# Cross attention: the two PSUM turn banks exchanged between the halves of the query projection, with the PE waits around them rearranged

A Trainium2 kernel in raw Bass, reviewed for correctness before it was run.

## The reference

~~~python
import numpy as np
import jax
import jax.numpy as jnp
def _softmax(x, axis=-1):
    return jax.nn.softmax(x, axis=axis)
def _gelu(x):
    return jax.nn.gelu(x, approximate=True)
def _silu(x):
    return jax.nn.silu(x)
def _sigmoid(x):
    return jax.nn.sigmoid(x)
def _layernorm(x, axis=-1, eps=1e-05):
    m = jnp.mean(x, axis=axis, keepdims=True)
    v = jnp.var(x, axis=axis, keepdims=True)
    return (x - m) / jnp.sqrt(v + eps)
def _scatter_add(tgt, idx, src, axis=0):
    return tgt.at[idx].add(src)
def _segment_sum(src, seg, n):
    return jax.ops.segment_sum(src, seg, n)
kernel_name = 'mk_pixart_seq_d1_seqx_r4_4d4d7d'
def setup_inputs(seed: int=0):
    np.random.seed(seed)
    _w = jnp.asarray
    def _rec_inputs():
        import jax
        import jax.numpy as jnp
        _rk = jax.random.key(seed)
        x = -0.0005207 + 1.001 * jax.random.normal(jax.random.fold_in(_rk, 1), (4, 1024, 256), jnp.float32)
        _lenS = 1024 - jax.random.randint(jax.random.fold_in(_rk, 7), (4,), 0, max(1, 1024 // 4) + 1, jnp.int32)
        _lenS2 = 77 - jax.random.randint(jax.random.fold_in(_rk, 8), (4,), 0, max(1, 77 // 4) + 1, jnp.int32)
        cond_1024 = 0.000887014 + 1.03683 * jax.random.normal(jax.random.fold_in(_rk, 11), (4, 256), jnp.float32)
        _ctx_768P = jax.random.normal(jax.random.fold_in(_rk, 12), (4, 16, 192), jnp.float32)
        _ctx_768c = jax.random.dirichlet(jax.random.fold_in(_rk, 512), 0.3 * jnp.ones((16,), jnp.float32), (4, 77))
        _ctx_768t = jnp.einsum('bsk,bkd->bsd', _ctx_768c, _ctx_768P)
        _ctx_768t = _ctx_768t * jax.lax.rsqrt(jnp.mean(jnp.square(_ctx_768t)) + 1e-12) * 0.953939
        ctx_768 = 0.000599585 + 1.00006 * (_ctx_768t + 0.3 * jax.random.normal(jax.random.fold_in(_rk, 612), (4, 77, 192), jnp.float32))
        return (x, cond_1024, ctx_768)
    x, cond_1024, ctx_768 = _rec_inputs()
    def _L0_xcond_setup():
        import jax, jax.numpy as jnp
        import numpy as np
        B, N, M = (2, 256, 128)
        D, H, DH = (256, 16, 64)
        MID = H * DH
        DC = 192
        MULT = 4
        EPS = 1e-05
        def _ln(x, w, b):
            mu = jnp.mean(x, -1, keepdims=True)
            var = jnp.mean((x - mu) ** 2, -1, keepdims=True)
            return (x - mu) * jax.lax.rsqrt(var + EPS) * w + b
        def _sincos(n, d):
            inv = 1.0 / 10000.0 ** (jnp.arange(0, d, 2, dtype=jnp.float32) / d)
            ang = jnp.arange(n, dtype=jnp.float32)[:, None] * inv[None, :]
            return (jnp.sin(ang), jnp.cos(ang))
        def _rope(x, sin, cos):
            s = sin[None, None]
            c = cos[None, None]
            xe = x[..., ::2]
            xo = x[..., 1::2]
            re = xe * c - xo * s
            ro = xe * s + xo * c
            return jnp.stack((re, ro), axis=-1).reshape(x.shape)
        def _heads(t):
            b, n, _ = t.shape
            return t.reshape(b, n, H, DH).transpose(0, 2, 1, 3)
        def _attn(xq, ctx, wq, wkv, wo, bo):
            q = _heads(xq @ wq)
            k, v = jnp.split(ctx @ wkv, 2, axis=-1)
            k = _heads(k)
            v = _heads(v)
            sq, cq = _sincos(q.shape[2], DH)
            sk, ck = _sincos(k.shape[2], DH)
            q = _rope(q, sq, cq)
            k = _rope(k, sk, ck)
            sim = jnp.einsum('bhnd,bhmd->bhnm', q, k) * DH ** (-0.5)
            a = jax.nn.softmax(sim, axis=-1)
            o = jnp.einsum('bhnm,bhmd->bhnd', a, v)
            o = o.transpose(0, 2, 1, 3).reshape(xq.shape[0], xq.shape[1], MID)
            return o @ wo + bo
        def _adaln(x, c, lw, lb, gw, gb, bw, bb):
            g = (c @ gw + gb)[:, None, :]
            bt = (c @ bw + bb)[:, None, :]
            return _ln(x, lw, lb) * (1.0 + g) + bt
        ks = jax.random.split(jax.random.key(seed), 24)
        s = 0.02
        inp = {'x': jax.random.normal(ks[0], (B, N, D), jnp.float32), 'cond': jax.random.normal(ks[1], (B, D), jnp.float32), 'context': jax.random.normal(ks[2], (B, M, DC), jnp.float32), 'ln1_w': jnp.ones((D,), jnp.float32), 'ln1_b': jnp.zeros((D,), jnp.float32), 'g1_w': jax.random.normal(ks[3], (D, D), jnp.float32) * s, 'g1_b': jnp.zeros((D,), jnp.float32), 'b1_w': jax.random.normal(ks[4], (D, D), jnp.float32) * s, 'b1_b': jnp.zeros((D,), jnp.float32), 'ln2_w': jnp.ones((D,), jnp.float32), 'ln2_b': jnp.zeros((D,), jnp.float32), 'g2_w': jax.random.normal(ks[5], (D, D), jnp.float32) * s, 'g2_b': jnp.zeros((D,), jnp.float32), 'b2_w': jax.random.normal(ks[6], (D, D), jnp.float32) * s, 'b2_b': jnp.zeros((D,), jnp.float32), 'sa_wq': jax.random.normal(ks[7], (D, MID), jnp.float32) * s, 'sa_wkv': jax.random.normal(ks[8], (D, 2 * MID), jnp.float32) * s, 'sa_wo': jax.random.normal(ks[9], (MID, D), jnp.float32) * s, 'sa_bo': jnp.zeros((D,), jnp.float32), 'ca_lnc_w': jnp.ones((DC,), jnp.float32), 'ca_lnc_b': jnp.zeros((DC,), jnp.float32), 'ca_wq': jax.random.normal(ks[10], (D, MID), jnp.float32) * s, 'ca_wkv': jax.random.normal(ks[11], (DC, 2 * MID), jnp.float32) * s, 'ca_wo': jax.random.normal(ks[12], (MID, D), jnp.float32) * s, 'ca_bo': jnp.zeros((D,), jnp.float32), 'ff_w1': jax.random.normal(ks[13], (D, MULT * D), jnp.float32) * s, 'ff_b1': jnp.zeros((MULT * D,), jnp.float32), 'ff_w2': jax.random.normal(ks[14], (MULT * D, D), jnp.float32) * s, 'ff_b2': jnp.zeros((D,), jnp.float32)}
        return inp
    _L0_xcond_all = _L0_xcond_setup()
    _L0_xcond_in = {k: v for k, v in _L0_xcond_all.items() if k in ('ln1_w', 'ln1_b', 'g1_w', 'g1_b', 'b1_w', 'b1_b', 'ln2_w', 'ln2_b', 'g2_w', 'g2_b', 'b2_w', 'b2_b', 'sa_wq', 'sa_wkv', 'sa_wo', 'sa_bo', 'ca_lnc_w', 'ca_lnc_b', 'ca_wq', 'ca_wkv', 'ca_wo', 'ca_bo', 'ff_w1', 'ff_b1', 'ff_w2', 'ff_b2')}
    del _L0_xcond_all
    return {'x': x, 'cond_1024': cond_1024, 'ctx_768': ctx_768, 'L0_xcond_ln1_w': _L0_xcond_in['ln1_w'], 'L0_xcond_ln1_b': _L0_xcond_in['ln1_b'], 'L0_xcond_g1_w': _L0_xcond_in['g1_w'], 'L0_xcond_g1_b': _L0_xcond_in['g1_b'], 'L0_xcond_b1_w': _L0_xcond_in['b1_w'], 'L0_xcond_b1_b': _L0_xcond_in['b1_b'], 'L0_xcond_ln2_w': _L0_xcond_in['ln2_w'], 'L0_xcond_ln2_b': _L0_xcond_in['ln2_b'], 'L0_xcond_g2_w': _L0_xcond_in['g2_w'], 'L0_xcond_g2_b': _L0_xcond_in['g2_b'], 'L0_xcond_b2_w': _L0_xcond_in['b2_w'], 'L0_xcond_b2_b': _L0_xcond_in['b2_b'], 'L0_xcond_sa_wq': _L0_xcond_in['sa_wq'], 'L0_xcond_sa_wkv': _L0_xcond_in['sa_wkv'], 'L0_xcond_sa_wo': _L0_xcond_in['sa_wo'], 'L0_xcond_sa_bo': _L0_xcond_in['sa_bo'], 'L0_xcond_ca_lnc_w': _L0_xcond_in['ca_lnc_w'], 'L0_xcond_ca_lnc_b': _L0_xcond_in['ca_lnc_b'], 'L0_xcond_ca_wq': _L0_xcond_in['ca_wq'], 'L0_xcond_ca_wkv': _L0_xcond_in['ca_wkv'], 'L0_xcond_ca_wo': _L0_xcond_in['ca_wo'], 'L0_xcond_ca_bo': _L0_xcond_in['ca_bo'], 'L0_xcond_ff_w1': _L0_xcond_in['ff_w1'], 'L0_xcond_ff_b1': _L0_xcond_in['ff_b1'], 'L0_xcond_ff_w2': _L0_xcond_in['ff_w2'], 'L0_xcond_ff_b2': _L0_xcond_in['ff_b2']}
def reference(x, cond_1024, ctx_768, L0_xcond_ln1_w, L0_xcond_ln1_b, L0_xcond_g1_w, L0_xcond_g1_b, L0_xcond_b1_w, L0_xcond_b1_b, L0_xcond_ln2_w, L0_xcond_ln2_b, L0_xcond_g2_w, L0_xcond_g2_b, L0_xcond_b2_w, L0_xcond_b2_b, L0_xcond_sa_wq, L0_xcond_sa_wkv, L0_xcond_sa_wo, L0_xcond_sa_bo, L0_xcond_ca_lnc_w, L0_xcond_ca_lnc_b, L0_xcond_ca_wq, L0_xcond_ca_wkv, L0_xcond_ca_wo, L0_xcond_ca_bo, L0_xcond_ff_w1, L0_xcond_ff_b1, L0_xcond_ff_w2, L0_xcond_ff_b2):
    import jax
    import jax.numpy as jnp
    def _L0_xcond_ref(x, cond, context, ln1_w, ln1_b, g1_w, g1_b, b1_w, b1_b, ln2_w, ln2_b, g2_w, g2_b, b2_w, b2_b, sa_wq, sa_wkv, sa_wo, sa_bo, ca_lnc_w, ca_lnc_b, ca_wq, ca_wkv, ca_wo, ca_bo, ff_w1, ff_b1, ff_w2, ff_b2):
        import jax, jax.numpy as jnp
        import numpy as np
        B, N, M = (2, 256, 128)
        D, H, DH = (256, 16, 64)
        MID = H * DH
        DC = 192
        MULT = 4
        EPS = 1e-05
        def _ln(x, w, b):
            mu = jnp.mean(x, -1, keepdims=True)
            var = jnp.mean((x - mu) ** 2, -1, keepdims=True)
            return (x - mu) * jax.lax.rsqrt(var + EPS) * w + b
        def _sincos(n, d):
            inv = 1.0 / 10000.0 ** (jnp.arange(0, d, 2, dtype=jnp.float32) / d)
            ang = jnp.arange(n, dtype=jnp.float32)[:, None] * inv[None, :]
            return (jnp.sin(ang), jnp.cos(ang))
        def _rope(x, sin, cos):
            s = sin[None, None]
            c = cos[None, None]
            xe = x[..., ::2]
            xo = x[..., 1::2]
            re = xe * c - xo * s
            ro = xe * s + xo * c
            return jnp.stack((re, ro), axis=-1).reshape(x.shape)
        def _heads(t):
            b, n, _ = t.shape
            return t.reshape(b, n, H, DH).transpose(0, 2, 1, 3)
        def _attn(xq, ctx, wq, wkv, wo, bo):
            q = _heads(xq @ wq)
            k, v = jnp.split(ctx @ wkv, 2, axis=-1)
            k = _heads(k)
            v = _heads(v)
            sq, cq = _sincos(q.shape[2], DH)
            sk, ck = _sincos(k.shape[2], DH)
            q = _rope(q, sq, cq)
            k = _rope(k, sk, ck)
            sim = jnp.einsum('bhnd,bhmd->bhnm', q, k) * DH ** (-0.5)
            a = jax.nn.softmax(sim, axis=-1)
            o = jnp.einsum('bhnm,bhmd->bhnd', a, v)
            o = o.transpose(0, 2, 1, 3).reshape(xq.shape[0], xq.shape[1], MID)
            return o @ wo + bo
        def _adaln(x, c, lw, lb, gw, gb, bw, bb):
            g = (c @ gw + gb)[:, None, :]
            bt = (c @ bw + bb)[:, None, :]
            return _ln(x, lw, lb) * (1.0 + g) + bt
        attn_in = _adaln(x, cond, ln1_w, ln1_b, g1_w, g1_b, b1_w, b1_b)
        x = _attn(attn_in, attn_in, sa_wq, sa_wkv, sa_wo, sa_bo) + x
        cross_in = _adaln(x, cond, ln1_w, ln1_b, g1_w, g1_b, b1_w, b1_b)
        ctx_n = _ln(context, ca_lnc_w, ca_lnc_b)
        x = _attn(cross_in, ctx_n, ca_wq, ca_wkv, ca_wo, ca_bo) + x
        ffn_in = _adaln(x, cond, ln2_w, ln2_b, g2_w, g2_b, b2_w, b2_b)
        h = jax.nn.gelu(ffn_in @ ff_w1 + ff_b1, approximate=False)
        x = h @ ff_w2 + ff_b2 + x
        return x
    x = _L0_xcond_ref(x, cond_1024, ctx_768, L0_xcond_ln1_w, L0_xcond_ln1_b, L0_xcond_g1_w, L0_xcond_g1_b, L0_xcond_b1_w, L0_xcond_b1_b, L0_xcond_ln2_w, L0_xcond_ln2_b, L0_xcond_g2_w, L0_xcond_g2_b, L0_xcond_b2_w, L0_xcond_b2_b, L0_xcond_sa_wq, L0_xcond_sa_wkv, L0_xcond_sa_wo, L0_xcond_sa_bo, L0_xcond_ca_lnc_w, L0_xcond_ca_lnc_b, L0_xcond_ca_wq, L0_xcond_ca_wkv, L0_xcond_ca_wo, L0_xcond_ca_bo, L0_xcond_ff_w1, L0_xcond_ff_b1, L0_xcond_ff_w2, L0_xcond_ff_b2)
    return x
_drawn_inputs = setup_inputs
def setup_inputs(seed=0):
    import zlib
    import numpy as np
    out = dict(_drawn_inputs(seed))
    spreads = {'L0_xcond_ln1_w': (1.0, 0.6),
     'L0_xcond_ln1_b': (0.0, 0.384),
     'L0_xcond_g1_b': (0.0, 0.8),
     'L0_xcond_b1_b': (0.0, 0.358),
     'L0_xcond_ln2_w': (1.0, 0.6),
     'L0_xcond_ln2_b': (0.0, 0.618),
     'L0_xcond_g2_b': (0.0, 0.694),
     'L0_xcond_b2_b': (0.0, 0.764),
     'L0_xcond_sa_bo': (0.0, 0.1),
     'L0_xcond_ca_lnc_w': (1.0, 0.6),
     'L0_xcond_ca_lnc_b': (0.0, 0.531),
     'L0_xcond_ca_bo': (0.0, 0.1),
     'L0_xcond_ff_b1': (0.0, 0.273),
     'L0_xcond_ff_b2': (0.0, 0.1)}
    factors = {'L0_xcond_g1_w': 7.962, 'L0_xcond_sa_wq': 8.0, 'L0_xcond_ca_wq': 8.0}
    for name, (base, spread) in spreads.items():
        noise = np.random.default_rng([zlib.crc32(name.encode()), seed]).standard_normal(out[name].shape)
        drawn = base * np.exp(spread * noise) if base else spread * noise
        out[name] = jnp.asarray(drawn.astype(out[name].dtype))
    for name, factor in factors.items():
        out[name] = (out[name] * factor).astype(out[name].dtype)
    return out
~~~

## The kernel before

This version passed the check below.

Parts that the change does not touch are left out, as marked.

~~~python
from contextlib import ExitStack
import numpy as np
import concourse.bass as bass
from concourse import mybir
F32 = mybir.dt.float32
F16 = mybir.dt.float16
ALU = mybir.AluOpType
ACT = mybir.ActivationFunctionType
AX_X = mybir.AxisListType.X
P = 128
B, N, D = 4, 1024, 256
M, DC = 77, 192
H, DH = 16, 64
MID = H * DH
HID = 4 * D
PAIRS = H // 2
TT = N // P
KD = D // P
KM = MID // P
HALF = N // 2
DH2 = 2 * DH
EPS = 1e-5
WS = 64.0
MS = 64.0
# ... lines 25 to 28 left out
def prepare(nc, tag, consts, x_src, cond, norm, weights, xT_hi, xT_lo, context=None):
    lnw, lnb, gw, gb, bw, bb = norm
    with ExitStack() as ctx:
        def sb(name, shape, dt=F32):
            return ctx.enter_context(nc.sbuf_tensor(f"{tag}_{name}", shape, dt))
        sems = []
        ctx.callback(clear_semaphores, nc, sems)
        def sem(name):
            sems.append(nc.alloc_semaphore(f"{tag}_{name}"))
# ... lines 38 to 56 left out
        ps_gate = ctx.enter_context(nc.psum_tensor(f"{tag}_gate", [P, 2, KD, B], F32))
        ps_t = [ctx.enter_context(nc.psum_tensor(f"{tag}_t{i}", [P, HALF], F32)) for i in range(4)]
# ... lines 59 to 73 left out
        VARIANCE, STEPS = 3, 8
        first_w = [0, 0] + [len(weights) * n // (B - 1) for n in range(1, B)]
        if context is not None:
# ... lines 77 to 84 left out
            ps_c = [ctx.enter_context(nc.psum_tensor(f"{tag}_c{k}", [P, HALF], F32)) for k in range(2)]
# ... lines 86 to 120 left out
        def _(act):
# ... lines 122 to 135 left out
            for b in range(B):
                if b + 2 < B:
                    deviations(b + 2)
                for n in range(4):
                    k, h = n // 2, n % 2
                    act.wait_ge(s_xn, 4 * b + n + 1)
                    act.activation(xT_hi[:, b, k, h * HALF:(h + 1) * HALF], xn[:, n, :], ACT.Copy).then_inc(s_hi, 1)
                if b + 2 < B:
                    normalise(b + 2)
                if context is not None and b == 2:
                    deviations(B)
                if context is not None and b == 3:
                    for k, rows, src in c_parts:
                        act.wait_ge(s_ct, k + 1)
                        act.activation(cT_hi[0:rows, :, k, :], src.rearrange("p (b m) -> p b m", m=M),
                                       ACT.Copy).then_inc(s_chi, 1)
                if b == 1:
                    act.wait_ge(s_w, 16 * len(weights))
                for src, w_hi, _, n in ((*w, n) for n, w in enumerate(weights) if first_w[b] <= n < first_w[b + 1]):
                    rows = min(P, src.shape[0])
                    act.activation(w_hi[0:rows], staged[0:rows, n, :], ACT.Copy, scale=WS).then_inc(s_whi, 1)
        @block.tensor
        def _(pe):
# ... lines 159 to 280 left out
def pair_at(j):
    if isinstance(j, int):
        return j // PAIRS % B, bass.ds(j % PAIRS * P, P)
    return (j >> 3) & (B - 1), bass.ds((j & (PAIRS - 1)) * P, P)
def split_product(pe, out, k_tiles, lhs, rhs, lhs_at, rhs_at, start=True, stop=True):
    terms = [(k, a, b) for k in k_tiles for a, b in ((0, 0), (1, 0), (0, 1))]
    for i, (k, a, b) in enumerate(terms):
# ... lines 288 to 307 left out
def self_attention(nc, consts, x_src, x_dst, bo, xT, wq, wk, wv, wo):
    NK = N // P
    G = B * PAIRS
    ropeC, ropeS, ones32 = consts["ropeC"], consts["ropeS"], consts["ones32"]
    K_AT, Q_AT = (0, 1), (4, 5)
    V_FIRST, V_SECOND = NK - 1, 2
    Y_AT = {1: (0,), 2: (1,), 3: (2, 3), 4: (4,), 5: (5,), 6: (6, 7)}
    with ExitStack() as ctx:
        def sb(name, shape, dt=F32):
            return ctx.enter_context(nc.sbuf_tensor(f"sa_{name}", shape, dt))
        def ps(name, shape):
            return ctx.enter_context(nc.psum_tensor(f"sa_{name}", shape, F32))
        def sem(name):
            return ctx.enter_context(nc.semaphore(f"sa_{name}"))
# ... lines 322 to 386 left out
        scratch = nc.dram_tensor("sa_scratch", (4, HALF), F32, kind="Internal").ap()
# ... lines 388 to 422 left out
        def _(sp):
            def swap(j, i):
                sp.wait_ge(s_kq_r[i], 2 * j + 2)
                sp.dma_start(swp[0:P:2, i, :], raw[1:P:2, i, :]).then_inc(s_swap[i], 16)
                sp.dma_start(swp[1:P:2, i, :], raw[0:P:2, i, :]).then_inc(s_swap[i], 16)
            def line(j):
                sp.wait_ge(s_mt_r, j + 1)
                for x in range(2):
                    sp.dma_start(m_line[DH * x:DH * x + 1, :], m_rows[TT * x:TT * x + TT, :]).then_inc(s_line, 16)
            def gather_sums(g):
                sp.wait_ge(s_sum_r, g + 1)
                for n in range(4):
                    sp.dma_start(few[32 * n:32 * n + 32, :], sums[32 * n:32 * n + 1, :]).then_inc(s_few, 16)
# ... lines 436 to 481 left out
        def _(pool):
            for i in (1, 0):
                pool.wait_ge(s_hi[i], 1)
                pool.tensor_tensor(lo[:, 0, i, :], raw[:, i, :], hi[:, 0, i, :], ALU.subtract).then_inc(s_lo[i], 1)
            pool.wait_ge(s_bo, 32)
            for g in range(G):
# ... lines 488 to 493 left out
        def _(pe):
            def project(j, i, c):
                b, pair = j // PAIRS, j % PAIRS
                cols = slice(pair * P, (pair + 1) * P)
                split_product(pe, projected(j, i, c), range(KD), (wk, wq)[i], xT, lambda k: (slice(None), k, cols),
                              lambda k: (slice(None), b, k, half(c))).then_inc(s_kq[i], 1)
            def project_v(j, c):
                b, pair = j // PAIRS, j % PAIRS
# ... lines 502 to 592 left out
            maxima_free(0, TT - 1, 2)
            pe.transpose(turn[1][0:2 * TT, 0:P], mx[:, 0, :], ident[:, :]).then_inc(s_mt, 1)
            project_v(0, 0)
            pe.wait_ge(s_kq_r[0], 4)
            for c in range(2):
                project(2, 1, c)
            for g in range(G):
                j = g + 1
                for kt in range(NK):
                    if j < G:
                        if kt == 0:
                            pe.wait_ge(s_kd, j + 1)
                            pe.wait_ge(s_hi[0], j + 1)
                            pe.wait_ge(s_hi[1], j + 1)
                            pe.wait_ge(s_mt_r, g + 1)
                            if g == 0:
                                pe.wait_ge(s_v_r, 1)
                        else:
# ... lines 611 to 617 left out
                            if kt == 1 and g >= 1:
                                pe.wait_ge(s_sum_r, g)
                            for b, t in y_tiles(g, kt - 1):
                                pe.wait_ge(s_yr, TT * b + t + 1)
# ... lines 622 to 656 left out
                    if kt == V_FIRST and j < G:
                        maxima_free(j, kt, 2)
                        pe.transpose(turn[1][0:2 * TT, 0:P], mx[:, j % 2, :], ident[:, :]).then_inc(s_mt, 1)
                        pe.wait_ge(s_p, score_count(g, kt, 0))
                        project_v(j, 0)
# ... lines 662 to 667 left out
            for t in range(TT):
                if t == 5:
                    pe.wait_ge(s_sum_r, G)
                if t == 6:
                    pe.wait_ge(s_oev, 2 * G)
# ... lines 673 to 677 left out
        def _(act):
            def evacuate_kq(j, i, c):
# ... lines 680 to 682 left out
                act.activation(raw[:, i, half(c)], projected(j, i, c), ACT.Copy,
                               scale=1.0 / WS).then_inc(s_kq_r[i], 1)
            def evacuate_v(j, c):
                act.wait_ge(s_v, 2 * j + c + 1)
                act.activation(v_pair[:, 4 * c:4 * c + 4, :], v_bank(j, c).rearrange("p (a b) -> p a b", b=P),
                               ACT.Copy, scale=1.0 / WS).then_inc(s_v_r, 1)
            def high(j, i):
                act.wait_ge(s_rot[i], j + 1)
                act.activation(hi[:, j % 3, i, :], raw[:, i, :], ACT.Copy).then_inc(s_hi[i], 1)
            def rises(j, t):
                act.wait_ge(s_diff, TT * j + t + 1)
                act.activation(rise_of(j, t), max_banks(j, t), ACT.Relu).then_inc(s_rise, 1)
            def row(j):
                act.wait_ge(s_mt, j + 1)
                act.activation(m_rows[:], turn[1][0:2 * TT, 0:P], ACT.Copy, scale=-1.0 / MS).then_inc(s_mt_r, 1)
            def exponentials(g, kt, c):
                act.wait_ge(s_st, score_count(g, kt, c))
# ... lines 700 to 703 left out
                act.activation(probs[:, kt % 2, c, :], ps_s[c][:, :], ACT.Exp,
                               scale=float(DH) ** -0.5).then_inc(s_p, 1)
            def evacuate_o(g, c):
                act.wait_ge(s_pv, 2 * NK * (g + 1) - 1 + c)
                if g >= 1:
                    act.wait_ge(s_ot, 2 * (g - 1) + c + 1)
                act.activation(o_pair[:, half(c)], ps_o[:, half(c)], ACT.Copy).then_inc(s_oev, 1)
            def evacuate_sums(g):
                act.wait_ge(s_sum, g + 1)
                if g >= 1:
                    act.wait_ge(s_few, 64 * g)
                act.activation(sums[:], turn[1], ACT.Copy).then_inc(s_sum_r, 1)
            for i in range(2):
                for c in range(2):
# ... lines 718 to 766 left out
        def _(dve):
            def multiply(j, i):
                dve.wait_ge(s_swap[i], 32 * (j + 1))
                dve.tensor_tensor(raw[:, i, :], raw[:, i, :], ropeC[:, :], ALU.mult).then_inc(s_mul[i], 1)
                dve.tensor_tensor(swp[:, i, :], swp[:, i, :], ropeS[:, :], ALU.mult).then_inc(s_mul[i], 1)
            def rotated(j, i):
                dve.wait_ge(s_mul[i], 2 * (j + 1))
                dve.tensor_tensor(raw[:, i, :], raw[:, i, :], swp[:, i, :], ALU.add).then_inc(s_rot[i], 1)
                if i == 0:
                    dve.wait_ge(s_rot[0], j + 1)
                    dve.tensor_tensor(kd[:, j % 2, :], raw[:, 0, HALF:N], raw[:, 0, 0:HALF],
                                      ALU.subtract).then_inc(s_kd, 1)
            def low(j, i):
                dve.wait_ge(s_hi[i], j + 1)
                dve.tensor_tensor(lo[:, j % 3, i, :], raw[:, i, :], hi[:, j % 3, i, :],
                                  ALU.subtract).then_inc(s_lo[i], 1)
            def maxima(j, t):
                dve.wait_ge(s_base, TT * j + t + 1)
                for x in range(2):
                    at = x * TT + t
                    larger = rise_of(j, t)[:, half(x)]
                    dve.tensor_tensor_reduce(out=larger, in0=max_banks(j, t)[:, half(x)], in1=larger, scale=1.0,
                                             scalar=-3.0e38, op0=ALU.add, op1=ALU.max,
                                             accum_out=mx[:, j % 2, at:at + 1]).then_inc(s_max, 1)
# ... lines 791 to 815 left out
            def residual(b, t):
                dve.wait_ge(s_y, TT * b + t + 1)
                dve.scalar_tensor_tensor(out=xr[:, t, :], in0=y_bank(b, t), scalar=1.0 / WS, in1=xr[:, t, :],
                                         op0=ALU.mult, op1=ALU.add).then_inc(s_yr, 1)
            dve.memset(m_line[:], 0.0).then_inc(s_init, 1)
# ... lines 821 to 881 left out
def project_context(nc, consts, cT, wk, wv, hi, lo, v_all):
    ropeC, ropeS = consts["ropeC"], consts["ropeS"]
    PH = PAIRS // 2
    with ExitStack() as ctx:
        def sb(name, shape, dt=F32):
            return ctx.enter_context(nc.sbuf_tensor(f"cv_{name}", shape, dt))
        sems = []
        ctx.callback(clear_semaphores, nc, sems)
        def sem(name):
            sems.append(nc.alloc_semaphore(f"cv_{name}"))
            return sems[-1]
        raw = sb("raw", [P, PAIRS, B, M])
        swp = sb("swp", [P, PAIRS, B, M])
        rot = sb("rot", [P, PAIRS, B, M])
        banks = [ctx.enter_context(nc.psum_tensor(f"cv_bank{i}", [P, HALF], F32)) for i in range(8)]
# ... lines 897 to 910 left out
        def _(sp):
            for n in range(2):
                sp.wait_ge(s_k_r, PH * (n + 1))
                sp.dma_start(swp[0:P:2, half(n)], raw[1:P:2, half(n)]).then_inc(s_swap[n], 16)
                sp.dma_start(swp[1:P:2, half(n)], raw[0:P:2, half(n)]).then_inc(s_swap[n], 16)
            for n in range(2):
                sp.wait_ge(s_swap[n], 32)
        @block.tensor
        def _(pe):
            for pair in range(PAIRS):
                split_product(pe, banks[pair][:, 0:B * M].rearrange("p (b m) -> p b m", m=M), range(KD), wk, cT,
                              lambda k: (slice(None), k, slice(pair * P, (pair + 1) * P)),
                              lambda k: (slice(None), slice(None), k, slice(0, M))).then_inc(s_k_w, 1)
            for n in range(2 * B):
                b, cs = n // 2, slice(n % 2 * HALF, (n % 2 + 1) * HALF)
                pe.wait_ge(s_k_r, n + 1)
                split_product(pe, banks[n][0:M, :], range(KD), cT, wv, lambda k: (slice(None), b, k, slice(0, M)),
                              lambda k: (slice(None), k, cs)).then_inc(s_v_w, 1)
        @block.scalar
        def _(act):
            for pair in range(PAIRS):
                act.wait_ge(s_k_w, pair + 1)
                act.activation(raw[:, pair], banks[pair][:, 0:B * M].rearrange("p (b m) -> p b m", m=M), ACT.Copy,
                               scale=1.0 / WS).then_inc(s_k_r, 1)
            for n in range(2 * B):
                act.wait_ge(s_v_w, n + 1)
                act.activation(v_all[:, n // 2, n % 2 * HALF:(n % 2 + 1) * HALF], banks[n][0:M, :], ACT.Copy,
                               scale=1.0 / WS).then_inc(s_v_r, 1)
                if n in (1, 5):
                    i = n // 4
                    act.wait_ge(s_rot, i + 1)
                    act.activation(hi[:, half(i)], rot[:, half(i)], ACT.Copy).then_inc(s_hi, 1)
        @block.vector
        def _(dve):
# ... lines 945 to 948 left out
            for n in range(2):
                dve.wait_ge(s_k_r, PH * (n + 1))
                dve.tensor_tensor(rows(rot, n), rows(raw, n), table(ropeC), ALU.mult).then_inc(s_cos, 1)
            for n in range(2):
                dve.wait_ge(s_swap[n], 32)
# ... lines 954 to 960 left out
def cross_attention(nc, consts, x_src, x_dst, bo, xT, k_hi, k_lo, v_all, wq, wo):
    G = B * PAIRS
    ropeC, ropeS, ones32 = consts["ropeC"], consts["ropeS"], consts["ones32"]
    with ExitStack() as ctx:
        def sb(name, shape, dt=F32):
            return ctx.enter_context(nc.sbuf_tensor(f"ca_{name}", shape, dt))
        def ps(name, shape):
            return ctx.enter_context(nc.psum_tensor(f"ca_{name}", shape, F32))
        def sem(name):
            return ctx.enter_context(nc.semaphore(f"ca_{name}"))
        hi = sb("hi", [P, 3, N], F16)
        lo = sb("lo", [P, 3, N], F16)
        raw = sb("raw", [P, 2, N])
        swp = sb("swp", [P, N])
        probs = sb("probs", [M, 2, N])
# ... lines 976 to 990 left out
        ps_t = ps("ps_t", [P, N])
        turn = [ps_t[:, 0:HALF], ps_t[:, HALF:N]]
        s_init = sem("s_init")
        s_bo = sem("s_bo")
# ... lines 995 to 997 left out
        s_q = sem("s_q")
        s_q_r = sem("s_q_r")
        s_swap = sem("s_swap")
        s_mul = sem("s_mul")
# ... lines 1002 to 1006 left out
        s_mt = sem("s_mt")
        s_mt_r = sem("s_mt_r")
        s_line = sem("s_line")
        s_st = sem("s_st")
# ... lines 1011 to 1013 left out
        s_sum = sem("s_sum")
        s_sum_r = sem("s_sum_r")
        s_few = sem("s_few")
        s_rec = sem("s_rec")
# ... lines 1018 to 1026 left out
        scratch = nc.dram_tensor("ca_scratch", (4, HALF), F32, kind="Internal").ap()
# ... lines 1028 to 1035 left out
        def y_bank(n):
            if n < TT * (B - 1):
                later = n - output_tile(G)
                return (turn[0] if later <= 0 else ps_s[:, 1, :] if later == 1 else turn[1])[:, 0:D]
            t = n % TT
            return (ps_s[:, t // 2, t % 2 * HALF:t % 2 * HALF + D] if t < 4 else turn[t - 4][:, 0:D] if t < 6 else
                    ps_o[:, (t - 6) * HALF:(t - 6) * HALF + D])
        @block.sync
        def _(sp):
            def swap(j):
                sp.wait_ge(s_q_r, 2 * j + 2)
                if j >= 1:
                    sp.wait_ge(s_rot, j)
                sp.dma_start(swp[0:P:2, :], raw[1:P:2, j % 2, :]).then_inc(s_swap, 16)
                sp.dma_start(swp[1:P:2, :], raw[0:P:2, j % 2, :]).then_inc(s_swap, 16)
            def line(j):
                sp.wait_ge(s_mt_r, j + 1)
                sp.dma_start(m_line[0:P:32, :], m_rows[:]).then_inc(s_line, 16)
            def gather_sums(g):
                sp.wait_ge(s_sum_r, g + 1)
                if g >= 1:
                    sp.wait_ge(s_scr, 16 * g)
# ... lines 1058 to 1080 left out
            swap(1)
            for g in range(G):
                if g + 2 < G:
                    swap(g + 2)
                line(g)
                n = output_tile(g - 1)
                if n is not None:
                    if n >= 2:
                        load(n - 2 + TT)
                    store(n)
                if g >= 2:
                    spread_inverses(g - 2)
                if g >= 1:
                    gather_sums(g - 1)
            spread_inverses(G - 2)
            gather_sums(G - 1)
            spread_inverses(G - 1)
            for n in range(output_tile(G - 1), TT * (B - 1)):
                load(n - 2 + TT)
                store(n)
            for n in range(TT * (B - 1) - 2, TT * (B - 1)):
                load(n + TT)
            for n in range(TT * (B - 1), TT * B):
                store(n)
            for n in range(2):
                sp.wait_ge(s_out[n], 16 * TT * B // 2)
            sp.wait_ge(s_swap, 32 * G)
            sp.wait_ge(s_line, 16 * G)
            sp.wait_ge(s_inv, 32 * G)
        @block.gpsimd
        def _(pool):
            pool.wait_ge(s_bo, 32)
            pool.wait_ge(s_x_first, 16)
            for h in range(2):
                hs = slice(TT // 2 * h, TT // 2 * (h + 1))
                pool.tensor_tensor(xr[:, hs, :], xr[:, hs, :], bo_row[:].broadcast_to([P, TT // 2, D]),
                                   ALU.add).then_inc(s_xb, 1)
            for n in range(TT, TT * B):
                pool.wait_ge(s_x[n % 2], 16 * ((n - TT) // 2 + 1))
                pool.tensor_tensor(xr[:, n % TT, :], xr[:, n % TT, :], bo_row[:, 0, :], ALU.add).then_inc(s_xb, 1)
        @block.tensor
        def _(pe):
            def project(j, c):
                b, pair = j // PAIRS, j % PAIRS
                cols = slice(pair * P, (pair + 1) * P)
                split_product(pe, turn[c], range(KD), wq, xT, lambda k: (slice(None), k, cols),
                              lambda k: (slice(None), b, k, half(c))).then_inc(s_q, 1)
            def bases(g):
                b, pair = g // PAIRS, g % PAIRS
                for t in range(TT):
                    at = t // 4 * HALF + t % 4 * M
                    for x in range(2):
                        ins = pe.matmul(ps_s[:, x, at:at + M],
                                        hi[rows(x), g % 3, t * P:(t + 1) * P], k_hi[rows(x), pair, b, :],
                                        start=True, stop=True)
                ins.then_inc(s_base, 1)
            def scores(g):
                b, pair, s = g // PAIRS, g % PAIRS, g % 3
                for c in range(2):
                    for n, (k, q) in enumerate(((k_hi, hi), (k_lo, hi), (k_hi, lo))):
                        for x in range(2):
                            pe.matmul(ps_s[0:M, c, half(x)], k[rows(x), pair, b, :], q[rows(x), s, half(c)],
                                      start=(n == 0), stop=False)
            def shift():
                for x in range(2):
                    for c in range(2):
                        quarter = slice(32 * (2 * x + c), 32 * (2 * x + c) + 32)
                        ins = pe.matmul(ps_s[0:M, c, half(x)], m_ones[quarter, 0:M], m_line[quarter, :],
                                        start=False, stop=True)
                ins.then_inc(s_st, 1)
            def values(g):
                b, pair = g // PAIRS, g % PAIRS
                for c in range(2):
                    pe.wait_ge(s_p, 2 * g + c + 1)
                    if g >= 1:
                        pe.wait_ge(s_oev, 2 * (g - 1) + c + 1)
                    for x in range(2):
                        at = pair * P + DH * x
                        ins = pe.matmul(ps_o[rows(x), half(c)], v_all[:, b, at:at + DH], probs[:, c, half(x)],
                                        start=True, stop=True)
                    ins.then_inc(s_pv, 1)
            def totals(g):
                for c in range(2):
                    for x in range(2):
                        n = 2 * x + c
                        ins = pe.matmul(turn[0][32 * n:32 * n + 32, :], ones32[0:M, 0:32], probs[:, c, half(x)],
                                        start=True, stop=True)
                ins.then_inc(s_sum, 1)
            def output(n, ks, start, stop):
                ts = slice(n % TT * P, n % TT * P + P)
                return split_product(pe, y_bank(n), ks, (o_hi, o_lo), wo,
                                     lambda k: (slice(None), (n // TT * PAIRS + k) % (2 * PAIRS), ts),
                                     lambda k: (slice(None), k, slice(None)), start, stop)
            for j in range(3):
                for c in range(2):
                    if j >= 1:
                        pe.wait_ge(s_q_r, 2 * (j - 1) + c + 1)
                    project(j, c)
            pe.wait_ge(s_init, 3)
            pe.wait_ge(s_bo, 32)
            for g in range(G):
                pe.wait_ge(s_hi, g + 1)
                if g >= 1:
                    pe.wait_ge(s_p, 2 * g)
                bases(g)
                if g >= 1:
                    values(g - 1)
                pe.wait_ge(s_max, g + 1)
                pe.wait_ge(s_q_r, 2 * min(g + 3, G))
                pe.transpose(turn[1][0:2 * TT, 0:P], mx[:, g % 2, :], ident[:, :]).then_inc(s_mt, 1)
                n = output_tile(g)
                if n is not None:
                    pe.wait_ge(s_ot, PAIRS * (n // TT + 1))
                    pe.wait_ge(s_yr, n)
                    output(n, range(KM), True, True).then_inc(s_y, 1)
                pe.wait_ge(s_lo, g + 1)
                scores(g)
                if n is not None:
                    pe.wait_ge(s_yr, n + 1)
                if g >= 1:
                    totals(g - 1)
                pe.wait_ge(s_line, 16 * (g + 1))
                shift()
                if g >= 1:
                    pe.wait_ge(s_sum_r, g)
                if g + 3 < G:
                    project(g + 3, 0)
                    pe.wait_ge(s_mt_r, g + 1)
                    project(g + 3, 1)
            for n in range(output_tile(G), TT * (B - 1)):
                pe.wait_ge(s_yr, n)
                if n == output_tile(G) + 1:
                    values(G - 1)
                    totals(G - 1)
                output(n, range(KM), True, True).then_inc(s_y, 1)
            most, first = KM - 3, TT * (B - 1)
            pe.wait_ge(s_ot, G - 3)
            for t in (0, 1, 2, 3, 5, 4, 6, 7):
                if t == 2:
                    pe.wait_ge(s_yr, first)
                if t == 4:
                    pe.wait_ge(s_sum_r, G)
                if t == 6:
                    pe.wait_ge(s_oev, 2 * G)
                output(first + t, range(most), True, False)
            pe.wait_ge(s_ot, G)
            for t in range(TT):
                output(first + t, range(most, KM), False, True).then_inc(s_y, 1)
        @block.scalar
        def _(act):
            def evacuate_q(j, c):
                act.wait_ge(s_q, 2 * j + c + 1)
                if j >= 2:
                    act.wait_ge(s_lo, j - 1)
                act.activation(raw[:, j % 2, half(c)], turn[c], ACT.Copy, scale=1.0 / WS).then_inc(s_q_r, 1)
            def high(j):
                act.wait_ge(s_rot, j + 1)
                act.activation(hi[:, j % 3, :], raw[:, j % 2, :], ACT.Copy).then_inc(s_hi, 1)
            def row(g):
                act.wait_ge(s_mt, g + 1)
                act.activation(m_rows[:], turn[1][0:2 * TT, 0:P], ACT.Copy, scale=-1.0 / MS).then_inc(s_mt_r, 1)
            def exponentials(g, c):
                act.wait_ge(s_st, g + 1)
                if g >= 1:
                    act.wait_ge(s_pv, 2 * (g - 1) + c + 1)
                    act.wait_ge(s_sum, g)
                act.activation(probs[:, c, :], ps_s[0:M, c, :], ACT.Exp,
                               scale=float(DH) ** -0.5).then_inc(s_p, 1)
            def evacuate_o(g, c):
                act.wait_ge(s_pv, 2 * g + c + 1)
                if g >= 3:
                    act.wait_ge(s_ot, g - 2)
                act.activation(o_pair[:, g % 3, half(c)], ps_o[:, half(c)], ACT.Copy).then_inc(s_oev, 1)
            def evacuate_sums(g):
                act.wait_ge(s_sum, g + 1)
                if g >= 1:
                    act.wait_ge(s_few, 16 * g)
                act.activation(sums[:], turn[0], ACT.Copy).then_inc(s_sum_r, 1)
            def high_output(g):
                act.wait_ge(s_div, g + 1)
                act.activation(o_hi[:, g % (2 * PAIRS), :], o_pair[:, g % 3, :], ACT.Copy).then_inc(s_ohi, 1)
            for j in range(2):
                for c in range(2):
                    evacuate_q(j, c)
            high(0)
            high(1)
            for c in range(2):
                evacuate_q(2, c)
            for g in range(G):
                if g >= 1:
                    evacuate_o(g - 1, 0)
                row(g)
                if g >= 1:
                    evacuate_o(g - 1, 1)
                if g >= 3:
                    high_output(g - 3)
                if g >= 1:
                    evacuate_sums(g - 1)
                for c in range(2):
                    exponentials(g, c)
# ... lines 1281 to 1292 left out
        def _(dve):
            def turned(j):
                dve.wait_ge(s_swap, 32 * (j + 1))
                dve.tensor_tensor(raw[:, j % 2, :], raw[:, j % 2, :], ropeC[:, :], ALU.mult).then_inc(s_mul, 1)
                dve.tensor_tensor(swp[:, :], swp[:, :], ropeS[:, :], ALU.mult).then_inc(s_mul, 1)
                dve.wait_ge(s_mul, 2 * (j + 1))
                dve.tensor_tensor(raw[:, j % 2, :], raw[:, j % 2, :], swp[:, :], ALU.add).then_inc(s_rot, 1)
            def low(j):
                dve.wait_ge(s_hi, j + 1)
                dve.tensor_tensor(lo[:, j % 3, :], raw[:, j % 2, :], hi[:, j % 3, :], ALU.subtract).then_inc(s_lo, 1)
            def maxima(g):
                dve.wait_ge(s_base, g + 1)
# ... lines 1305 to 1317 left out
            def residual(n):
                t = n % TT
                dve.wait_ge(s_y, n + 1)
                dve.wait_ge(s_xb, 2 if n < TT else 2 + n - TT + 1)
                dve.scalar_tensor_tensor(out=xr[:, t, :], in0=y_bank(n), scalar=1.0 / WS, in1=xr[:, t, :],
                                         op0=ALU.mult, op1=ALU.add).then_inc(s_yr, 1)
            dve.memset(m_line[:], 0.0).then_inc(s_init, 1)
# ... lines 1325 to 1359 left out
def feed_forward(nc, tag, x_src, x_dst, b1, b2, xT, w1, w2):
    with ExitStack() as ctx:
        def sb(name, shape, dt=F32):
            return ctx.enter_context(nc.sbuf_tensor(f"{tag}_{name}", shape, dt))
        def sem(name):
            return ctx.enter_context(nc.semaphore(f"{tag}_{name}"))
# ... lines 1366 to 1371 left out
        ps_h = [ctx.enter_context(nc.psum_tensor(f"{tag}_ps_h{i}", [P, N], F32)) for i in range(2)]
        ps_y = [ctx.enter_context(nc.psum_tensor(f"{tag}_ps_y{i}", [P, HALF], F32)) for i in range(4)]
# ... lines 1374 to 1401 left out
        def _(pe):
            with pe.Fori(0, B) as b:
                for m in range(KM):
# ... lines 1405 to 1409 left out
                    for c in range(2):
                        cs, ms = slice(c * HALF, (c + 1) * HALF), slice(m * P, (m + 1) * P)
                        ins = split_product(pe, ps_h[m % 2][:, cs], range(KD), w1, xT, lambda k, ms=ms: (slice(None), k, ms),
                                            lambda k, cs=cs: (slice(None), b, k, cs))
                    ins.then_inc(s_h, 1)
                pe.wait_ge(s_yr, 1 + TT * b)
                output_projection(pe, h_hi, h_lo, w2, [t[:, 0:D] for t in ps_y], s_y, s_yr, b, s_lo, 1)
        @block.scalar
        def _(act):
            act.sem_inc(s_g, 1)
            act.wait_ge(s_b, 32)
            with act.Fori(0, B) as b:
                for m in range(KM):
# ... lines 1423 to 1425 left out
                    act.activation(hid[:, m % 2, :], ps_h[m % 2][:, :], ACT.Gelu, bias=b1_col[:, m:m + 1],
                                   scale=1.0 / WS).then_inc(s_g, 1)
        @block.vector
        def _(dve):
# ... lines 1430 to 1432 left out
            with dve.Fori(0, B // 2) as bb:
                for par in range(2):
# ... lines 1435 to 1446 left out
                    for t in range(TT):
                        dve.wait_ge(s_y, TT * b + t + 1)
                        dve.scalar_tensor_tensor(out=xr[:, par, t, :], in0=ps_y[t % 4][:, 0:D], scalar=1.0 / WS,
                                                 in1=xr[:, par, t, :], op0=ALU.mult, op1=ALU.add).then_inc(s_yr, 1)
def load_constants(nc, consts, cosines, sines):
    with ExitStack() as ctx:
        ident = ctx.enter_context(nc.sbuf_tensor("const_ident", [P, P], F32))
        s_load = ctx.enter_context(nc.semaphore("const_load"))
        s_made = ctx.enter_context(nc.semaphore("const_made"))
# ... lines 1456 to 1467 left out
def program(nc, a, identity, cosines, sines, out):
    with ExitStack() as top:
        def keep(name, shape, dt=F32):
            return top.enter_context(nc.sbuf_tensor(name, shape, dt))
        consts = {"identity": identity, "ident16": keep("ident16", [P, P], F16),
                  "ropeC": keep("ropeC", [P, N]), "ropeS": keep("ropeS", [P, N]), "ones32": keep("ones32", [P, DH])}
        x1 = nc.dram_tensor("x_after_self", (B, N, D), F32, kind="Internal").ap()
        x2 = nc.dram_tensor("x_after_cross", (B, N, D), F32, kind="Internal").ap()
        xT = (keep("xT_hi", [P, B, KD, N], F16), keep("xT_lo", [P, B, KD, N], F16))
        load_constants(nc, consts, cosines, sines)
        def units(src, pair, width):
# ... lines 1479 to 1486 left out
        def split_pair(ctx, name, k, width):
            return tuple(ctx.enter_context(nc.sbuf_tensor(f"{name}_{part}", [P, k, width], F16)) for part in ("hi", "lo"))
        norm1 = [a[n] for n in ("ln1_w", "ln1_b", "g1_w", "g1_b", "b1_w", "b1_b")]
        norm2 = [a[n] for n in ("ln2_w", "ln2_b", "g2_w", "g2_b", "b2_w", "b2_b")]
        for tag, src in (("sa", a["x"]), ("ca", x1)):
            with ExitStack() as ctx, ExitStack() as early:
                wq, wo = split_pair(ctx, f"{tag}_wq", KD, MID), split_pair(ctx, f"{tag}_wo", KM, D)
                if tag == "ca":
                    k_hi, k_lo = (ctx.enter_context(nc.sbuf_tensor(n, [P, PAIRS, B, M], F16)) for n in ("k_hi", "k_lo"))
                    v_all = ctx.enter_context(nc.sbuf_tensor("v_all", [M, B, MID], F32))
                wk, wv = (split_pair(early, f"{tag}_{n}", KD, MID) for n in ("wk", "wv"))
                wkv = a[f"{tag}_wkv"]
                pieces = units(a[f"{tag}_wq"], wq, MID) + units(wkv[:, 0:MID], wk, MID)
                pieces += units(wkv[:, MID:2 * MID], wv, MID) + units(a[f"{tag}_wo"], wo, D)
                if tag == "sa":
                    prepare(nc, "sap", consts, src, a["cond_1024"], norm1, pieces, *xT)
                    self_attention(nc, consts, src, x1, a["sa_bo"], xT, wq, wk, wv, wo)
                else:
                    cT = tuple(early.enter_context(nc.sbuf_tensor(f"cT_{part}", [P, B, KD, M], F16))
                               for part in ("hi", "lo"))
                    prepare(nc, "cap", consts, src, a["cond_1024"], norm1, pieces, *xT,
                            context=(a["ctx_768"], a["ca_lnc_w"], a["ca_lnc_b"], *cT))
                    project_context(nc, consts, cT, wk, wv, k_hi, k_lo, v_all)
                    early.close()
                    cross_attention(nc, consts, src, x2, a["ca_bo"], xT, k_hi, k_lo, v_all, wq, wo)
        with ExitStack() as ctx:
            w1 = split_pair(ctx, "w1", KD, HID)
            w2 = split_pair(ctx, "w2", KM, D)
            pieces = units(a["ff_w1"], w1, HID) + units(a["ff_w2"], w2, D)
            prepare(nc, "ffp", consts, x2, a["cond_1024"], norm2, pieces, *xT)
            feed_forward(nc, "ff", x2, out, a["ff_b1"], a["ff_b2"], xT, w1, w2)
def rope_tables():
    inv = (np.float32(1.0) / np.float32(10000.0) ** (np.arange(0, DH, 2, dtype=np.float32) / np.float32(DH)))
# ... lines 1520 to 1523 left out
def kernel(**inputs):
# ... lines 1525 to 1530 left out
    aps = {name: nc.dram_tensor(f"in_{name}", v.shape, mybir.dt.from_np(v.dtype), kind="ExternalInput").ap()
           for name, v in arrays.items()}
    out = nc.dram_tensor("out_x", (B, N, D), F32, kind="ExternalOutput").ap()
# ... lines 1534 to 1538 left out
~~~

## The change

In cross attention, two PSUM banks, `turn[0]` and `turn[1]`, are shared by the query projection, the transposed row maxima, the softmax totals and the output tiles. The change sends query half 0 to `turn[1]` and half 1 to `turn[0]`. The first half of the next projection then waits only for the early maxima evacuation (`s_mt_r`). The wait for the later totals evacuation (`s_sum_r`) moves down to the second half, the only projection half that now uses the totals bank, so PE can start projecting sooner.

~~~diff
--- before.py
+++ after.py
@@ -1122,9 +1122,9 @@
         def _(pe):
             def project(j, c):
                 b, pair = j // PAIRS, j % PAIRS
                 cols = slice(pair * P, (pair + 1) * P)
-                split_product(pe, turn[c], range(KD), wq, xT, lambda k: (slice(None), k, cols),
+                split_product(pe, turn[1 - c], range(KD), wq, xT, lambda k: (slice(None), k, cols),
                               lambda k: (slice(None), b, k, half(c))).then_inc(s_q, 1)
             def bases(g):
                 b, pair = g // PAIRS, g % PAIRS
                 for t in range(TT):
@@ -1200,13 +1200,13 @@
                 if g >= 1:
                     totals(g - 1)
                 pe.wait_ge(s_line, 16 * (g + 1))
                 shift()
-                if g >= 1:
-                    pe.wait_ge(s_sum_r, g)
                 if g + 3 < G:
+                    pe.wait_ge(s_mt_r, g + 1)
                     project(g + 3, 0)
-                    pe.wait_ge(s_mt_r, g + 1)
+                    if g >= 1:
+                        pe.wait_ge(s_sum_r, g)
                     project(g + 3, 1)
             for n in range(output_tile(G), TT * (B - 1)):
                 pe.wait_ge(s_yr, n)
                 if n == output_tile(G) + 1:
@@ -1231,9 +1231,9 @@
             def evacuate_q(j, c):
                 act.wait_ge(s_q, 2 * j + c + 1)
                 if j >= 2:
                     act.wait_ge(s_lo, j - 1)
-                act.activation(raw[:, j % 2, half(c)], turn[c], ACT.Copy, scale=1.0 / WS).then_inc(s_q_r, 1)
+                act.activation(raw[:, j % 2, half(c)], turn[1 - c], ACT.Copy, scale=1.0 / WS).then_inc(s_q_r, 1)
             def high(j):
                 act.wait_ge(s_rot, j + 1)
                 act.activation(hi[:, j % 3, :], raw[:, j % 2, :], ACT.Copy).then_inc(s_hi, 1)
             def row(g):
~~~

## The check

The check is the build for the chip, then a run in the instruction-level simulator with its race detector on. The run must end, and the outputs must be finite and agree with the reference within bounds. The ways it can end:

A. it passes
B. a data race: two accesses to the same memory (SBUF, PSUM or DRAM) that nothing orders, a PSUM bank conflict among them
C. a semaphore race: a wait that different increments can meet, or an increment or clear that is not ordered with a wait and can change what the wait sees
D. deadlock or hang: instructions wait on each other for ever, whether the build finds the cycle, the simulator stops, or the run times out
E. NaN or inf turns up in an output or on the way
F. wrong values: finite, but they differ from the reference by more than the check allows
G. a read of memory that was never written or still holds another tile's data, or an access out of bounds
H. the build refuses the kernel: no space, an operand or instruction that the hardware rules do not allow, or a check of the builder such as low-precision accumulation
I. the chip stops the program with an error

## The review, before the run

**Bank exchange.** `project` writes `turn[1 - c]` and `evacuate_q` reads `turn[1 - c]`, so the two sides agree. The `s_q` and `s_q_r` counts still rise in the order c = 0, 1. In the prologue, `pe.wait_ge(s_q_r, 2 * (j - 1) + c + 1)` frees the same bank that is written next. Safe.

**turn[1] in the loop.** The transpose of trip g waits for `s_q_r` at `2 * min(g + 3, G)`, so every projection issued so far has been read. `row(g)` then reads the bank. `project(g + 3, 0)` follows `pe.wait_ge(s_mt_r, g + 1)`. Safe.

**turn[0] while g + 3 < G.** The output tile is released by `pe.wait_ge(s_yr, n + 1)` before `totals(g - 1)`. The totals are released by `pe.wait_ge(s_sum_r, g)` before `project(g + 3, 1)`. Trip 0 has no totals, and its `s_q_r` wait of 6 covers `project(2, 1)`. Safe.

**Deadlock.** `row(g)` needs only the transpose. `evacuate_sums(g - 1)` needs `s_sum` and an older `s_few`. Neither needs the projection that now waits for it, so no cycle appears.

**turn[0] when g + 3 >= G.** The old `pe.wait_ge(s_sum_r, g)` ran on every trip from 1. It now sits inside `if g + 3 < G`, so with G = 32 it is gone for g = 29, 30 and 31. In those trips it guarded the next output tile rather than a projection.
- Trip 29 writes `totals(28)`. Trip 30 writes an output tile into `turn[0]`. Before that, PE waits for `s_p` at 60. ACT issues `evacuate_sums(28)` before `exponentials(29, c)`, so in-order ACT completion covers it.
- Trip 30 writes `totals(29)`. Trip 31 waits for `s_p` at 62, which covers it in the same way.
- Trip 31 writes `totals(30)`. PE then waits for `s_line` at 512, runs `shift()` and leaves the loop. There is no trip 32 to wait for `s_p` at 64.

**The first tile after the loop.** `range(output_tile(G), TT * (B - 1))` begins with n = `output_tile(G)`. For it `later` is 0, so `y_bank(n)` is `turn[0]`. The three bank choices suggest n = 21, but the argument does not need the number.

The only wait before that matmul is `pe.wait_ge(s_yr, n)`. It is satisfied by the residual of the previous tile, which PE already waited for inside the loop, before `totals(30)`. It therefore says nothing about a reader of `totals(30)`.

The `s_line` wait does not help either. `line(31)` depends on `row(31)`, and ACT issues `row(31)` before `evacuate_o(30, 1)`, `high_output(28)` and `evacuate_sums(30)`. On SP, `gather_sums(30)` comes after `line(31)`.

The wait for `s_p` at 64 comes only in `values(G - 1)`, at n = `output_tile(G) + 1`, which is one tile too late.

So the ACT read `act.activation(sums[:], turn[0], ACT.Copy)` for group 30 and the PE write of the first tail tile touch the same bank with nothing ordering them. The Trainium skill's "PSUM — Partial Sum Buffer" says a TensorE write and a ScalarE access to one bank and quadrant at once raise a collision error, so this is also a hazard on the chip. The time of the line DMA may often hide it, but a race detector that works from order should still report it.

**Rest of the tail.** `totals(31)` follows `s_yr` for the `turn[0]` tile. The third tail tile uses `turn[1]` after `row(31)`, ordered by `s_line`. The final t = 4 tile keeps its `s_sum_r` wait at G. Safe.

**Shapes, dtypes and numerics.** Both banks have the same shape, and the products are unchanged.

**Least trust:** the first pass of the output loop after `for g in range(G)`, which lost the `s_sum_r` wait at 31.

A 5%, B 88%, C 2%, D 1%, E 0.5%, F 2%, G 0.5%, H 0.5%, I 0.5%.

Forecast: B.

## The result

The version failed with a data race.

~~~text
PsumBankConflict: PSUM bank conflict (core 0): Activation READ(ca_ps_t) and the earlier PE WRITE(ca_ps_t) both use PSUM bank 6, partitions 0-31, and nothing orders them: the earlier instruction is PE instruction #11818 and engine Activation is only synchronized with PE instructions through #11812. Two engines may not access one 2048-byte PSUM bank within the same 32-partition quadrant at the same time, reads included and whether or not their bytes overlap (here partitions 0-127 on PE and 0-127 on Activation): the bank is one single-ported RAM per partition and the hardware does not arbitrate. On trn2 the NEFF runs to completion and NRT reports TRAINIUM_NC_ERROR_TYPE_PSUM_COLLISION (NRT_EXEC_COMPLETED_WITH_ERR, code 1004), a colliding read can return corrupted data and a colliding Activation or DVE write is mostly dropped; measured for every pairing of a PE write, an Activation read or write and a DVE read or write in one block, clean across quadrants and across banks. Order the two with a semaphore wait, or put them on different banks. (neuron-cc's scheduler fences such pairs, in a pass concourse does not run; Tile serializes the accesses to each PSUM bank.)
Prior Instruction I-24096 :  PE Matmult out=[dt.float32@ca_ps_t_set:[[1024, 128], [1, 256]]] in=[dt.float16@ca_wo_hi_set:[[2048, 128], [1, 256]], dt.float16@ca_o_lo_set+640:[[16384, 128], [1, 128]]] start_tensor_calc=False stop_tensor_calc=False tile_size=(128, 128) tile_position=(0, 0) 
Current Instruction I-25269 : ACT Activation wait:S[ca_s_few]>=480 out=[dt.float32@ca_sums_set:[[512, 128], [1, 512]]] in=[dt.float32@ca_ps_t_set:[[1024, 128], [1, 512]], 0, 1, 0] func=ActivationFunctionType.Copy  update:S[ca_s_sum_r]++1
~~~

## The repair

A later version passed the same check. Against the failing version:

~~~diff
--- before.py
+++ after.py
@@ -1186,35 +1186,39 @@
                 if g >= 1:
                     values(g - 1)
                 pe.wait_ge(s_max, g + 1)
                 pe.wait_ge(s_q_r, 2 * min(g + 3, G))
                 pe.transpose(turn[1][0:2 * TT, 0:P], mx[:, g % 2, :], ident[:, :]).then_inc(s_mt, 1)
                 n = output_tile(g)
                 if n is not None:
                     pe.wait_ge(s_ot, PAIRS * (n // TT + 1))
                     pe.wait_ge(s_yr, n)
+                    pe.wait_ge(s_sum_r, g - 1)
                     output(n, range(KM), True, True).then_inc(s_y, 1)
                 pe.wait_ge(s_lo, g + 1)
                 scores(g)
                 if n is not None:
                     pe.wait_ge(s_yr, n + 1)
                 if g >= 1:
+                    if g >= 2:
+                        pe.wait_ge(s_sum_r, g - 1)
                     totals(g - 1)
                 pe.wait_ge(s_line, 16 * (g + 1))
                 shift()
                 if g + 3 < G:
                     pe.wait_ge(s_mt_r, g + 1)
                     project(g + 3, 0)
                     if g >= 1:
                         pe.wait_ge(s_sum_r, g)
                     project(g + 3, 1)
             for n in range(output_tile(G), TT * (B - 1)):
                 pe.wait_ge(s_yr, n)
+                pe.wait_ge(s_sum_r, G - 1)
                 if n == output_tile(G) + 1:
                     values(G - 1)
                     totals(G - 1)
                 output(n, range(KM), True, True).then_inc(s_y, 1)
             most, first = KM - 3, TT * (B - 1)
             pe.wait_ge(s_ot, G - 3)
             for t in (0, 1, 2, 3, 5, 4, 6, 7):
                 if t == 2:
                     pe.wait_ge(s_yr, first)
~~~

## Which parts matter

Each of these was run through the same check:

- only the part of the repair at lines 1195 to 1195 (from `output(n, range(KM), True, True).then_inc(s_y, 1)`) of the failing version: failed with a data race, as before
- only the part of the repair at lines 1201 to 1201 (from `totals(g - 1)`) of the failing version: failed with a data race, as before
- only the part of the repair at lines 1212 to 1212 (from `if n == output_tile(G) + 1:`) of the failing version: passed the check

## Why

**The fault.** Before the change, every trip from 1 on ran `pe.wait_ge(s_sum_r, g)` after `shift()`. The change moved that wait inside `if g + 3 < G`, in front of `project(g + 3, 1)`. G is `B * PAIRS` = 32, so the wait is lost on trips 29, 30 and 31. The exchange of `turn[c]` for `turn[1 - c]` is made on both the PE and ACT sides and does not cause the fault.

**Trip 31 to the tail.** On PE, trip 31 issues `totals(30)` into `turn[0]`, waits for `s_line`, runs `shift()` and leaves the loop. The first tail tile has n = `output_tile(G)`. There `later` is 0, so `y_bank(n)` is `turn[0]`, and the only new wait is `pe.wait_ge(s_yr, n)`.

That count was already met inside the loop, before `totals(30)`. The `s_line` wait depends on `row(31)`, which ACT issues before `evacuate_sums(30)`. So nothing orders the tile's write with `act.activation(sums[:], turn[0], ACT.Copy)`.

**The message.**
- The ACT instruction waits for `ca_s_few` at 480 = 16 * 30, so it is `evacuate_sums(30)`. Its wait for `s_sum` at 31 ties it to PE up to the last matmul of `totals(30)`.
- The PE matmul reads `ca_o_lo` at offset 640 = 5 * 128, slot 0, with `ca_wo_hi` at offset 0. That is k = 0 of a tile with n % 8 = 5 and n // 8 even: tile 5 or tile 21.
- Every tile issued inside the loop precedes `totals(30)` in PE order, so it would already be ordered. The tile is therefore the tail tile 21, and `output_tile(G)` is 21.
- The gap from #11812 to #11818 fits four `shift()` matmuls and then the first two terms of the tile, if waits take no number.

**The repair.** `pe.wait_ge(s_sum_r, G - 1)` in the tail loop waits for 31, which is reached when `evacuate_sums(30)` completes. That is the value the old wait required on trip 31. With this line alone the check passed. It orders the read before the write, so it cures the fault rather than silencing the check.

The other two additions, before the in-loop `output(n, ...)` and before `totals(g - 1)`, have nothing to do with this failure. Each alone failed with a data race, as before, and the check passes without both. The code shows why: `pe.wait_ge(s_p, 2 * g)` comes earlier in the trip, and ACT issues `evacuate_sums(g - 2)` before `exponentials(g - 1, c)`. By then `s_sum_r` is already at least g - 1.

**Not settled.** The runs do not say what values the failing version would have produced. They also do not show the real time between the two accesses on a chip.

## On a chip

It could do harm. The Trainium skill's "PSUM — Partial Sum Buffer" says that a TensorE write and a ScalarE read of one bank and quadrant at once raise a collision error and that the read mostly returns wrong data. By the code, if the tile's write lands first without overlapping the read, `sums` takes output values in its first 256 columns in place of the totals of group 30; whether either happens in a given run depends on timing that nothing shown measures.

## The review in hindsight

The forecast was right, and so were the place and both instructions. The deciding step was to treat the moved wait as deleted for the last trips and ask what it had guarded there: "In those trips it guarded the next output tile rather than a projection." Following `turn[0]` through trips 29, 30 and 31 then separated the two trips still covered by `s_p` from the one that leaves the loop and reaches the first tail tile with no wait that covers the read.

The claim that `s_p` at 60 and 62 covers trips 30 and 31 was borne out: the tail wait alone passed. The message also confirms tile 21, which the review inferred from the three bank choices.

One remark had no support: "The time of the line DMA may often hide it". No timing was worked out for the line DMA against the ACT work ahead of `evacuate_sums(30)`, and the checker listed the PE write as the earlier access.

## What to carry to other kernels

When a wait moves inside a condition, list the trips on which the condition is false and find what the wait protected there; it may have guarded a different user of the same bank than the one it now stands next to. Check the code after the loop as well, since a wait at the top of each trip can cover every trip but the last. Two engines on one PSUM bank and quadrant need an order even when the data dependence seems distant, so check at each reuse of the bank which wait shows that its last reader has finished.
